# A change to a kernel

A Trainium2 kernel in raw Bass. Each change is traced through the code before it is run; then its result is given, and at the end why.

## The inputs

The reference program's inputs, by name, type and shape:

~~~text
x: float32 [2, 512, 512]
ctx_2048: float32 [2, 1024, 512]
L0_xattn_ln1_w: float32 [512]
L0_xattn_ln1_b: float32 [512]
L0_xattn_ln2_w: float32 [512]
L0_xattn_ln2_b: float32 [512]
L0_xattn_maa_x: float32 [512]
L0_xattn_maa_w1: float32 [512, 160]
L0_xattn_maa_w2: float32 [5, 32, 512]
L0_xattn_maa_stack: float32 [1, 5, 512]
L0_xattn_time_decay: float32 [512]
L0_xattn_td_w1: float32 [512, 64]
L0_xattn_td_w2: float32 [64, 512]
L0_xattn_u: float32 [32, 16, 1]
L0_xattn_Wr: float32 [512, 512]
L0_xattn_Wk: float32 [512, 512]
L0_xattn_Wv: float32 [512, 512]
L0_xattn_Wg: float32 [512, 512]
L0_xattn_Wo: float32 [512, 512]
L0_xattn_gn_w: float32 [512]
L0_xattn_gn_b: float32 [512]
L0_xattn_ffn_maa_k: float32 [512]
L0_xattn_ffn_maa_r: float32 [512]
L0_xattn_Wfk: float32 [512, 512]
L0_xattn_Wfr: float32 [512, 512]
L0_xattn_Wfv: float32 [512, 512]
L1_xattn_ln1_w: float32 [512]
L1_xattn_ln1_b: float32 [512]
L1_xattn_ln2_w: float32 [512]
L1_xattn_ln2_b: float32 [512]
L1_xattn_maa_x: float32 [512]
L1_xattn_maa_w: float32 [512]
L1_xattn_maa_k: float32 [512]
L1_xattn_maa_v: float32 [512]
L1_xattn_maa_r: float32 [512]
L1_xattn_maa_g: float32 [512]
L1_xattn_maa_w1: float32 [512, 160]
L1_xattn_maa_w2: float32 [5, 32, 512]
L1_xattn_time_decay: float32 [512]
L1_xattn_decay_w1: float32 [512, 64]
L1_xattn_decay_w2: float32 [64, 512]
L1_xattn_faaaa: float32 [32, 16, 1]
L1_xattn_Wr: float32 [512, 512]
L1_xattn_Wk: float32 [512, 512]
L1_xattn_Wv: float32 [512, 512]
L1_xattn_Wg: float32 [512, 512]
L1_xattn_Wo: float32 [512, 512]
L1_xattn_gn_w: float32 [512]
L1_xattn_gn_b: float32 [512]
L1_xattn_fmaa_k: float32 [512]
L1_xattn_fmaa_r: float32 [512]
L1_xattn_fWk: float32 [512, 512]
L1_xattn_fWr: float32 [512, 512]
L1_xattn_fWv: float32 [512, 512]
~~~

## The kernel

This version passes the check below.

~~~python
import concourse.bass as bass
from concourse import mybir
from contextlib import ExitStack
P = 128
E = 512
G = E // P
B = 2
S = 512
NL = 2
HS = 16
T = 128
NT = S // T
C = G * B
BT = B * T
U = C * T
BANK = 512
DM, DD, NF = 32, 64, 5
LEVELS = 7
PAIR_LEVELS = 4
LN_EPS = 1e-5
(V_LN1W, V_LN1B, V_LN2W, V_LN2B, V_MAAX, V_MAA0, V_TD, V_U, V_GNW, V_GNB, V_FK, V_FR) = \
    (0, 1, 2, 3, 4, 5, 10, 11, 12, 13, 14, 15)
NV = 16
F_W, F_K, F_V, F_R, F_G = range(NF)
MXBUF = {F_W: 3, F_K: 0, F_V: 1, F_R: 2, F_G: 3}
ORDER = [PAIR_LEVELS, LEVELS, 5, 6]
VEC_FIRST, VEC_LAYER, VEC_TILE = 41, 12, 68
def build(nc, x_in, vec_in, maa1_in, maa2_in, dec1_in, dec2_in, sq_in, st_in, const_in, out):
    fp32 = mybir.dt.float32
    ALU = mybir.AluOpType
    ACT = mybir.ActivationFunctionType
    AX = mybir.AxisListType
    ctx = ExitStack()
    with ctx:
        def sb(name, shape):
            return ctx.enter_context(nc.sbuf_tensor(name, shape, fp32))
        def ps(name, cols):
            return ctx.enter_context(nc.psum_tensor(name, [P, cols], fp32))
        def sem(name):
            return ctx.enter_context(nc.semaphore(name))
        X = sb("X", [P, G, B, S])
        SQW = ("Wk", "Wv", "Wr", "Wg", "Wo", "Wfk", "Wfr", "Wfv")
        W = {k: sb(k, [P, G, E]) for k in SQW}
        MAA1 = sb("MAA1", [P, G, NF * DM])
        MAA2 = sb("MAA2", [P, E])
        LOWB = sb("LOWB", [P, E])
        MAA2B, DEC2 = LOWB[0:DM, :], LOWB[DD:2 * DD, :]
        DEC1 = sb("DEC1", [P, G, DD])
        VEC = sb("VEC", [P, NL, NV, G])
        CONST = sb("CONST", [P, 3 * P + 3])
        IDENT, HEAD, CHMEAN = (CONST[:, i * P:(i + 1) * P] for i in range(3))
        LMASK, EPS, ZERO = (CONST[:, 3 * P + i:3 * P + i + 1] for i in range(3))
        HEADU = sb("HEADU", [P, G, P])
        CTX0 = sb("CTX0", [P, C * HS + 2 * C])
        XA = sb("XA", [P, G, B, T + 1])
        CARRYA = sb("CARRYA", [P, G, B])
        CARRYC = sb("CARRYC", [P, G, B])
        SX = sb("SX", [P, G, B, T])
        XM = sb("XM", [P, G, B, T])
        SQ = sb("SQ", [P, G, B, T])
        RSTD = sb("RSTD", [P, B, T])
        TH1 = sb("TH1", [P, BT])
        THB = sb("THB", [P, BT])
        TH2, DTH = THB[0:DM, :], THB[DD:2 * DD, :]
        MX = [sb(f"MX{i}", [P, G, B, T]) for i in range(4)]
        RB = [sb(f"RB{i}", [P, U]) for i in range(4)]
        KB = [sb(f"KB{i}", [P, U]) for i in range(3)]
        WT = sb("WT", [P, 2 * U])
        VB = sb("VB", [P, U])
        GT = sb("GT", [P, U])
        OE = sb("OE", [P, U])
        PR = [sb(f"PR{i}", [P, BANK]) for i in range(3)]
        QB = sb("QB", [P, BANK])
        RD = sb("RD", [P, BANK])
        GMEAN = sb("GMEAN", [P, P // HS * C])
        GSTD = sb("GSTD", [P, P // HS * C])
        VT = sb("VT", [P, C, P])
        KT = sb("KT", [P, C, P])
        NST = 3
        ST = [sb(f"ST{i}", [P, C // 2, P]) for i in range(NST)]
        STATE = sb("STATE", [P, C, P])
        PT = ps("PT", 2 * BANK)
        PM = ps("PM", 2 * BANK)
        PO = ps("PO", 2 * BANK)
        EX = [ps(f"EX{i}", BANK) for i in range(2)]
        WOFF = [2 * U - (2 * U >> i) for i in range(LEVELS + 1)]
        def wt(i):
            return WT[:, WOFF[i]:WOFF[i] + (U >> i)]
        def halves(ap, m):
            v = ap.rearrange("p (k h t) -> p k h t", h=2, t=m)
            return v[:, :, 0, :], v[:, :, 1, :]
        def pairs(ap):
            v = ap.rearrange("p (k h) -> p k h", h=2)
            return v[:, :, 0], v[:, :, 1]
        def flat(t):
            return t[:, :, :, :].rearrange("p g b t -> p (g b t)")
        CHUNKS = [(-1, 0, BANK), (-1, BANK, BANK)]
        for i in range(PAIR_LEVELS):
            m = 1 << i
            nb = BANK // (m * m)
            CHUNKS += [(i, k, nb) for k in range(0, U // (2 * m), nb)]
        NCH = len(CHUNKS)
        BUFFER = [c % 3 if c < 6 else (c - 3) % 5 for c in range(NCH)]
        FORMER = [max((b for b in range(c) if BUFFER[b] == BUFFER[c]), default=None) for c in range(NCH)]
        CH_END = {i: max(n for n, c in enumerate(CHUNKS) if c[0] == i) + 1 for i in range(-1, PAIR_LEVELS)}
        TURNS = []
        for i in ORDER:
            for q in range(1 if i == LEVELS else T // (2 << i)):
                TURNS += [(i, q, h) for h in range(2)]
        NTURN = len(TURNS)
        APPLIED = [sum(u[0] != LEVELS for u in TURNS[:t + 1]) for t in range(NTURN)]
        NAPPLY = APPLIED[-1]
        FIRST_TURN = [[u[0] for u in TURNS].index(i) for i in ORDER]
        AHEAD = 12
        MIX_AFTER_PRODUCT = [12, 15]
        MIX_AFTER_SUM = [10, 12]
        MIX_AFTER_USE = [9, 11]
        MIX_AFTER_TURN = {1: F_V, 5: F_R, 9: F_G}
        DECAY_AFTER_TURN = 3
        KEY_AFTER_TURN = {10: 0, 11: 1, 13: 2}
        NEXT_K_AT = 12
        SCALE4_AT = 11
        EARLY = CH_END[2]
        KT_AFTER_TURN = {1: 1, 5: 2, 9: 3}
        PR += [flat(XM)[:, h * BANK:(h + 1) * BANK] for h in range(2)]
        KTS = [flat(SQ), KT[:, :, :].rearrange("p c t -> p (c t)")]
        FGATE = flat(MX[2])
        def kt_rows(j, c):
            return KTS[j % 2][:, c * P:(c + 1) * P]
        def half_rows(t, h):
            return t[:, h * (C // 2):(h + 1) * (C // 2), :].rearrange("p c t -> p (c t)")
        names = """const_loaded x_first x_rest vec_loaded low_loaded out_stored
            vec_order act_order
            mean_a centred_a squared_a var_a std_a
            mean_c centred_c squared_c var_c std_c
            xxx_ready hid_ready hid_tanh mix_ready mix_scaled mixed
            dhid_ready dhid_tanh k_ready v_ready r_ready g_ready dec_ready
            k_copied v_copied r_copied g_done decay_done
            scaled halves_copied product_ready pairs_summed pairs_used part_ready pairs_joined
            vt_ready vt_copied kt_ready kt_copied kv_ready kv_masked carry_used applied state_done
            wkv_summed gcentred gsquared gvar_ready gstd gnormed gback gweighted gated
            normed_a weighted_a left_cleared
            wo_ready x1_ready fk_in fr_in fk_ready fk_relu fk_squared fr_ready fr_gate fv_ready ffn_gated tiles_done""".split()
        s = {k: sem(k) for k in names}
        w_loaded = {k: sem("loaded_" + k) for k in SQW}
        block = ctx.enter_context(nc.Block())
        def tiles(eng, tile):
            for l in range(NL):
                after = l + 1 if l + 1 < NL else None
                with eng.Fori(0, NT - 2) as tau:
                    tile(l * NT + tau, l, tau, l, l, False, (tau + 2) * T)
                tile(l * NT + NT - 2, l, NT - 2, l, after, True, 0)
                tile(l * NT + NT - 1, l, NT - 1, after, after, False, T)
        @block.sync
        def _(sp):
            def low(l):
                sp.dma_start(MAA1[:, :, :], maa1_in[l]).then_inc(s["low_loaded"], 16)
                sp.dma_start(MAA2[:, :], maa2_in[l, 0:P, :]).then_inc(s["low_loaded"], 16)
                sp.dma_start(MAA2B, maa2_in[l, P:P + DM, :]).then_inc(s["low_loaded"], 16)
                sp.dma_start(DEC1[:, :, :], dec1_in[l]).then_inc(s["low_loaded"], 16)
                sp.dma_start(DEC2, dec2_in[l]).then_inc(s["low_loaded"], 16)
            sp.dma_start(X[:, :, :, 0:T], x_in[:, :, :, 0:T]).then_inc(s["x_first"], 16)
            sp.dma_start(CONST[:, :], const_in).then_inc(s["const_loaded"], 16)
            sp.dma_start(CTX0[:, :], st_in[:, :]).then_inc(s["const_loaded"], 16)
            sp.dma_start(VEC[:, :, :, :], vec_in).then_inc(s["vec_loaded"], 16)
            low(0)
            for j, k in enumerate(SQW):
                sp.dma_start(W[k][:, :, :], sq_in[0, j]).then_inc(w_loaded[k], 16)
                if k == "Wg":
                    sp.dma_start(X[:, :, :, T:S], x_in[:, :, :, T:S]).then_inc(s["x_rest"], 16)
            for l in range(1, NL):
                sp.wait_ge(s["mix_ready"], l * NT * 2 * NF)
                sp.wait_ge(s["dhid_ready"], l * NT)
                sp.wait_ge(s["dec_ready"], l * NT)
                low(l)
                for j, k in enumerate(SQW):
                    sp.wait_ge(s[dict(Wk="k_ready", Wv="v_ready", Wr="r_ready", Wg="g_ready", Wo="wo_ready",
                                      Wfk="fk_ready", Wfr="fr_ready", Wfv="fv_ready")[k]], l * NT)
                    sp.dma_start(W[k][:, :, :], sq_in[l, j]).then_inc(w_loaded[k], 16)
            for tau in range(NT):
                sp.wait_ge(s["tiles_done"], (NL - 1) * NT + tau + 2)
                sp.dma_start(out[:, :, :, tau * T:(tau + 1) * T], X[:, :, :, tau * T:(tau + 1) * T]).then_inc(s["out_stored"], 16)
            sp.wait_ge(s["out_stored"], 16 * NT)
        @block.gpsimd
        def _(pool):
            def add_mix(m, f):
                pool.wait_ge(s["mix_scaled"], m * 2 * NF + 2 * f + 2)
                mx = MX[MXBUF[f]]
                nc.gpsimd.tensor_tensor(mx[:, :, :, :], mx[:, :, :, :], XA[:, :, :, 1:T + 1], ALU.add).then_inc(s["mixed"], 1)
            def first_products(m, nxt, lo, hi):
                pool.wait_ge(s["k_copied"], m + 1)
                pool.wait_ge(s["r_copied"], m + 1)
                products(m, nxt, lo, hi)
            def products(n, nxt, lo, hi):
                for c in range(lo, hi):
                    i, k0, nb = CHUNKS[c]
                    if i >= 1 and c == CH_END[i - 1]:
                        pool.wait_ge(s["scaled"], n * LEVELS + i)
                        pool.wait_ge(s["halves_copied"], n * 2 * LEVELS + 2 * i)
                    if c == 6 and nxt:
                        pool.wait_ge(s["weighted_a"], n + 2)
                    elif c == 6:
                        pool.wait_ge(s["fk_in"], n)
                    if FORMER[c] is not None:
                        pool.wait_ge(s["pairs_summed"], n * NCH + FORMER[c] + 1)
                    o = PR[BUFFER[c]]
                    if i < 0:
                        nc.gpsimd.tensor_tensor(o[:, :], RB[0][:, k0:k0 + nb], KB[0][:, k0:k0 + nb], ALU.mult).then_inc(s["product_ready"], 1)
                    else:
                        h = 1 << i
                        r = halves(RB[i % 4][:, :], h)[1][:, k0:k0 + nb, :]
                        k = halves(KB[i % 3][:, :], h)[0][:, k0:k0 + nb, :]
                        shape = [P, nb, h, h]
                        nc.gpsimd.tensor_tensor(o[:, :].rearrange("p (k t s) -> p k t s", t=h, s=h),
                                                r.unsqueeze(3).broadcast_to(shape), k.unsqueeze(2).broadcast_to(shape),
                                                ALU.mult).then_inc(s["product_ready"], 1)
            def tile(n, l, tau, ln, lp, opens, t0p):
                m, p = n + 1, n + 2
                at = AHEAD
                for f, upto in enumerate(MIX_AFTER_PRODUCT):
                    products(n, ln is not None, at, upto)
                    at = upto
                    if ln is not None:
                        add_mix(m, f)
                products(n, ln is not None, at, NCH)
                pool.wait_ge(s["part_ready"], n + 1)
                o = halves(OE[:, :], 1 << (PAIR_LEVELS - 1))[1]
                nc.gpsimd.tensor_tensor(o, o, RD[:, :].rearrange("p (k t) -> p k t", t=1 << (PAIR_LEVELS - 1)), ALU.add).then_inc(s["pairs_joined"], 1)
                if ln is not None:
                    for f in range(len(MIX_AFTER_PRODUCT), NF):
                        add_mix(m, f)
                if ln is not None:
                    first_products(m, lp is not None, 0, AHEAD)
                pool.wait_ge(s["ffn_gated"], n + 1)
                xn = X[:, :, :, bass.ds(tau * T, T)].rearrange("p g b t -> p (g b) t")
                nc.gpsimd.tensor_tensor(xn, xn, FGATE.rearrange("p (c t) -> p c t", c=C), ALU.add).then_inc(s["tiles_done"], 1)
            for f in range(NF):
                add_mix(0, f)
            first_products(0, True, 0, AHEAD)
            tiles(pool, tile)
        @block.scalar
        def _(act):
            def square_centred(m, k):
                act.wait_ge(s["centred_" + k], m + 1)
                nc.scalar.activation(flat(SQ), flat(XM), ACT.Square).then_inc(s["squared_" + k], 1)
            def deviation(m, k, var):
                act.wait_ge(s["var_" + k], m + 1)
                nc.scalar.activation(RSTD[:, :, :], var.rearrange("p (b t) -> p b t", b=B), ACT.Sqrt, bias=EPS).then_inc(s["std_" + k], 1)
            def weight_a(m, l):
                act.wait_ge(s["normed_a"], m + 1)
                for g in range(G):
                    last = nc.scalar.activation(XA[:, g, :, 1:T + 1], XM[:, g, :, :], ACT.Identity,
                                                scale=VEC[:, l, V_LN1W, g:g + 1], bias=VEC[:, l, V_LN1B, g:g + 1])
                last.then_inc(s["weighted_a"], 1)
            def hidden_tanh(m):
                act.wait_ge(s["hid_ready"], m + 1)
                nc.scalar.activation(TH1[:, :], PM[:, 0:BT], ACT.Tanh)
                nc.scalar.activation(TH2, PM[0:DM, BT:2 * BT], ACT.Tanh).then_inc(s["hid_tanh"], 1)
            def decay_hidden_tanh(m):
                act.wait_ge(s["dhid_ready"], m + 1)
                nc.scalar.activation(DTH, PM[DD:2 * DD, 0:BT], ACT.Tanh).then_inc(s["dhid_tanh"], 1)
            def take_k(m):
                act.wait_ge(s["k_ready"], m + 1)
                nc.scalar.activation(KB[0][:, :], PT[:, :], ACT.Copy).then_inc(s["k_copied"], 1)
            def take_decay(m, l):
                act.wait_ge(s["dec_ready"], m + 1)
                for g in range(G):
                    nc.scalar.activation(WT[:, g * BT:(g + 1) * BT], PM[:, g * BT:(g + 1) * BT], ACT.Exp,
                                         bias=VEC[:, l, V_TD, g:g + 1]).then_inc(s["act_order"], 1)
                act.wait_ge(s["act_order"], (m + 1) * G)
                nc.scalar.activation(wt(0), wt(0), ACT.Exp, scale=-1.0).then_inc(s["decay_done"], 1)
            def take_v(m):
                act.wait_ge(s["v_ready"], m + 1)
                nc.scalar.activation(VB[:, :], PT[:, :], ACT.Copy).then_inc(s["v_copied"], 1)
            def take_r(m):
                act.wait_ge(s["r_ready"], m + 1)
                nc.scalar.activation(RB[0][:, :], PM[:, :], ACT.Copy).then_inc(s["r_copied"], 1)
            def take_gate(m):
                act.wait_ge(s["g_ready"], m + 1)
                nc.scalar.activation(GT[:, :], PT[:, :], ACT.Silu).then_inc(s["g_done"], 1)
            def copy_halves(n, i):
                h = 1 << i
                if i == 0:
                    act.wait_ge(s["r_copied"], n + 1)
                else:
                    act.wait_ge(s["scaled"], n * LEVELS + i)
                    act.wait_ge(s["halves_copied"], n * 2 * LEVELS + 2 * i)
                if 0 <= i - 2 < PAIR_LEVELS:
                    act.wait_ge(s["product_ready"], n * NCH + CH_END[i - 2])
                if i == PAIR_LEVELS + 1:
                    r = halves(RB[PAIR_LEVELS % 4][:, :], 1 << PAIR_LEVELS)[0]
                    nc.scalar.activation(r, ZERO.unsqueeze(2).broadcast_to([P, U >> (PAIR_LEVELS + 1), 1 << PAIR_LEVELS]), ACT.Copy).then_inc(s["left_cleared"], 1)
                if i == 6:
                    act.wait_ge(s["kt_ready"], n * 2 * len(ORDER) + 2)
                nc.scalar.activation(halves(RB[(i + 1) % 4][:, :], h)[0], halves(RB[i % 4][:, :], h)[0], ACT.Copy).then_inc(s["halves_copied"], 1)
                nc.scalar.activation(halves(KB[(i + 1) % 3][:, :], h)[1], halves(KB[i % 3][:, :], h)[1], ACT.Copy).then_inc(s["halves_copied"], 1)
            def take_vt(n):
                for h in range(2):
                    act.wait_ge(s["vt_ready"], n * 2 + h + 1)
                    nc.scalar.activation(half_rows(VT, h), PT[:, h * BANK:(h + 1) * BANK], ACT.Copy).then_inc(s["vt_copied"], 1)
            def take_kt(n, j):
                scale = LMASK if ORDER[j] == 4 else 1.0
                if j > 1:
                    act.wait_ge(s["kv_ready"], n * NTURN + FIRST_TURN[j - 1])
                for h in range(2):
                    act.wait_ge(s["kt_ready"], n * 2 * len(ORDER) + 2 * j + h + 1)
                    nc.scalar.activation(KTS[j % 2][:, h * BANK:(h + 1) * BANK], PT[:, h * BANK:(h + 1) * BANK], ACT.Copy, scale=scale).then_inc(s["kt_copied"], 1)
            def tile(n, l, tau, ln, lp, opens, t0p):
                m, p = n + 1, n + 2
                nxt = ln is not None
                copy_halves(n, 4)
                take_kt(n, 0)
                copy_halves(n, 5)
                copy_halves(n, 6)
                take_kt(n, 1)
                if nxt:
                    decay_hidden_tanh(m)
                for j in range(2, len(ORDER)):
                    take_kt(n, j)
                act.wait_ge(s["gcentred"], n + 1)
                nc.scalar.activation(flat(SQ), flat(XM), ACT.Square).then_inc(s["gsquared"], 1)
                if nxt:
                    take_k(m)
                act.wait_ge(s["gvar_ready"], n + 1)
                nc.scalar.activation(GSTD[:, :], GSTD[:, :], ACT.Sqrt, bias=EPS, scale=1.0 / HS).then_inc(s["gstd"], 1)
                if nxt:
                    take_decay(m, ln)
                act.wait_ge(s["gback"], n + 1)
                for g in range(G):
                    last = nc.scalar.activation(flat(XM)[:, g * BT:(g + 1) * BT], PO[:, g * BT:(g + 1) * BT], ACT.Identity,
                                                scale=VEC[:, l, V_GNW, g:g + 1], bias=VEC[:, l, V_GNB, g:g + 1])
                last.then_inc(s["gweighted"], 1)
                if nxt:
                    take_v(m)
                    take_r(m)
                    copy_halves(m, 0)
                square_centred(n, "c")
                if nxt:
                    copy_halves(m, 1)
                deviation(n, "c", EX[1][:, 0:BT])
                if nxt:
                    take_gate(m)
                if lp is not None:
                    square_centred(p, "a")
                ffn = KTS[1]
                act.wait_ge(s["fk_ready"], n + 1)
                nc.scalar.activation(ffn, PO[:, :], ACT.Relu).then_inc(s["fk_relu"], 1)
                if lp is not None:
                    deviation(p, "a", PM[:, BANK:BANK + BT])
                act.wait_ge(s["fk_relu"], n + 1)
                nc.scalar.activation(ffn, ffn, ACT.Square).then_inc(s["fk_squared"], 1)
                if lp is not None:
                    weight_a(p, lp)
                if nxt:
                    copy_halves(m, 2)
                act.wait_ge(s["fr_ready"], n + 1)
                nc.scalar.activation(FGATE, PM[:, :], ACT.Sigmoid).then_inc(s["fr_gate"], 1)
                if nxt:
                    take_vt(m)
                    copy_halves(m, 3)
                if lp is not None:
                    hidden_tanh(p)
            act.wait_ge(s["const_loaded"], 32)
            act.wait_ge(s["vec_loaded"], 16)
            square_centred(0, "a")
            deviation(0, "a", PM[:, BANK:BANK + BT])
            weight_a(0, 0)
            hidden_tanh(0)
            decay_hidden_tanh(0)
            take_k(0)
            take_decay(0, 0)
            take_v(0)
            take_r(0)
            copy_halves(0, 0)
            take_gate(0)
            square_centred(1, "a")
            copy_halves(0, 1)
            deviation(1, "a", PM[:, BANK:BANK + BT])
            weight_a(1, 0)
            copy_halves(0, 2)
            take_vt(0)
            copy_halves(0, 3)
            hidden_tanh(1)
            tiles(act, tile)
        @block.tensor
        def _(pe):
            HALVES = (range(0, G // 2), range(G // 2, G))
            def square(out_ps, w, rhs, done, groups=range(G)):
                for go in groups:
                    for gi in range(G):
                        last = nc.tensor.matmul(out_ps[:, go * BT:(go + 1) * BT], w[:, gi, go * P:(go + 1) * P],
                                                rhs[:, gi * BT:(gi + 1) * BT], start=(gi == 0), stop=(gi == G - 1))
                if G - 1 in groups:
                    last.then_inc(done, 1)
            def channel_mean(out_ps, rhs, done):
                for g in range(G):
                    last = nc.tensor.matmul(out_ps, CHMEAN, rhs(g), start=(g == 0), stop=(g == G - 1))
                last.then_inc(done, 1)
            def mean_a(m, t0):
                channel_mean(PM[:, 0:BT], lambda g: X[:, g, :, bass.ds(t0, T)], s["mean_a"])
            def squared_mean(m, k, out_ps):
                pe.wait_ge(s["squared_" + k], m + 1)
                channel_mean(out_ps, lambda g: flat(SQ)[:, g * BT:(g + 1) * BT], s["var_" + k])
            def hidden(m, l):
                pe.wait_ge(s["low_loaded"], (l + 1) * 5 * 16)
                pe.wait_ge(s["xxx_ready"], m + 1)
                xxx = flat(MX[0])
                for g in range(G):
                    nc.tensor.matmul(PM[:, 0:BT], MAA1[:, g, 0:P], xxx[:, g * BT:(g + 1) * BT], start=(g == 0), stop=(g == G - 1))
                for g in range(G):
                    last = nc.tensor.matmul(PM[0:DM, BT:2 * BT], MAA1[:, g, P:P + DM], xxx[:, g * BT:(g + 1) * BT],
                                            start=(g == 0), stop=(g == G - 1))
                last.then_inc(s["hid_ready"], 1)
            def mix(m, f):
                w2, th = (MAA2[DM * f:DM * f + DM, :], TH1[DM * f:DM * f + DM, :]) if f < 4 else (MAA2B, TH2)
                for h in range(2):
                    if f == F_W:
                        pe.wait_ge(s["hid_tanh"], m + 1)
                    else:
                        pe.wait_ge(s["mix_scaled"], m * 2 * NF + 2 * (f - 1) + h + 1)
                    if f == F_R:
                        pe.wait_ge(s["dhid_tanh"], m + 1)
                    for g in (2 * h, 2 * h + 1):
                        last = nc.tensor.matmul(PM[:, g * BT:(g + 1) * BT], w2[:, g * P:(g + 1) * P], th, start=True, stop=True)
                    last.then_inc(s["mix_ready"], 1)
            def decay_hidden(m):
                pe.wait_ge(s["mixed"], m * NF + F_W + 1)
                pe.wait_ge(s["mix_scaled"], m * 2 * NF + 2 * F_V + 1)
                x = flat(MX[MXBUF[F_W]])
                for g in range(G):
                    last = nc.tensor.matmul(PM[DD:2 * DD, 0:BT], DEC1[:, g, :], x[:, g * BT:(g + 1) * BT], start=(g == 0), stop=(g == G - 1))
                last.then_inc(s["dhid_ready"], 1)
            def project(m, l, f, name, out_ps, done, groups=range(G)):
                pe.wait_ge(w_loaded[name], (l + 1) * 16)
                pe.wait_ge(s["mixed"], m * NF + f + 1)
                square(out_ps, W[name], flat(MX[MXBUF[f]]), s[done], groups)
            def decay(m):
                pe.wait_ge(s["mixed"], (m + 1) * NF)
                for g in range(G):
                    last = nc.tensor.matmul(PM[:, g * BT:(g + 1) * BT], DEC2[:, g * P:(g + 1) * P], DTH, start=True, stop=True)
                last.then_inc(s["dec_ready"], 1)
            def transposes(src, h, done):
                for c in range(h * (C // 2), (h + 1) * (C // 2)):
                    last = nc.tensor.transpose(PT[:, c * P:(c + 1) * P], src[:, c * T:(c + 1) * T], IDENT)
                last.then_inc(done, 1)
            def turn_v(m):
                pe.wait_ge(s["v_copied"], m + 1)
                pe.wait_ge(s["g_done"], m + 1)
                for h in range(2):
                    transposes(VB, h, s["vt_ready"])
            def sum_pairs(n, lo, hi):
                for c in range(lo, hi):
                    i = CHUNKS[c][0]
                    pe.wait_ge(s["product_ready"], n * NCH + c + 1)
                    if c >= 2:
                        pe.wait_ge(s["pairs_used"], n * NCH + c - 1)
                    if i < 0:
                        for j in range(2):
                            last = nc.tensor.matmul(EX[c % 2][:, j * BT:(j + 1) * BT], HEADU[:, 2 * c + j, :],
                                                    PR[BUFFER[c]][:, j * BT:(j + 1) * BT], start=True, stop=True)
                    else:
                        last = nc.tensor.matmul(EX[c % 2][:, :], HEAD, PR[BUFFER[c]][:, :], start=True, stop=True)
                    last.then_inc(s["pairs_summed"], 1)
            def kv(n, t):
                i, q, h = TURNS[t]
                w = 1 << i
                lo, wide = (0, P) if i == LEVELS else (2 * w * q, max(w, DM))
                if t >= 2:
                    pe.wait_ge(s["kv_masked"], n * NTURN + t - 1)
                for j in range(C // 2):
                    c = h * (C // 2) + j
                    last = nc.tensor.matmul(EX[(NCH + t) % 2][:, j * P:(j + 1) * P], kt_rows(ORDER.index(i), c)[lo:lo + wide, :], VT[lo:lo + wide, c, :],
                                            start=True, stop=True)
                last.then_inc(s["kv_ready"], 1)
            def apply(n, t):
                i, q, h = TURNS[t]
                if i == LEVELS:
                    return
                w = 1 << i
                lo, wide = (2 * w * q, 2 * w) if w < DM else (2 * w * q + w, w)
                pe.wait_ge(s["kv_masked"], n * NTURN + t + 1)
                if t == 0:
                    pe.wait_ge(s["left_cleared"], n + 1)
                for j in range(C // 2):
                    c = h * (C // 2) + j
                    last = nc.tensor.matmul(PO[lo:lo + wide, c * P:(c + 1) * P], RB[i % 4][:, c * T + lo:c * T + lo + wide], ST[t % NST][:, j, :],
                                            start=False, stop=False, skip_group_check=True)
                last.then_inc(s["applied"], 1)
            def tile(n, l, tau, ln, lp, opens, t0p):
                m, p = n + 1, n + 2
                nxt = ln is not None
                at = EARLY
                for f, upto in enumerate(MIX_AFTER_SUM):
                    sum_pairs(n, at, upto)
                    at = upto
                    if nxt:
                        mix(m, f)
                sum_pairs(n, at, NEXT_K_AT)
                for h in range(2):
                    pe.wait_ge(s["scaled"], n * LEVELS + 4)
                    pe.wait_ge(s["halves_copied"], n * 2 * LEVELS + 8)
                    pe.wait_ge(s["vt_copied"], n * 2 + h + 1)
                    transposes(KB[4 % 3], h, s["kt_ready"])
                sum_pairs(n, NEXT_K_AT, NCH)
                pe.wait_ge(s["tiles_done"], n + 1)
                pe.wait_ge(s["scaled"], (n + 1) * LEVELS)
                pe.wait_ge(s["halves_copied"], (n + 1) * 2 * LEVELS)
                for c in range(C):
                    last = nc.tensor.matmul(PO[:, c * P:(c + 1) * P], RB[LEVELS % 4][:, c * T:(c + 1) * T], STATE[:, c, :],
                                            start=(c % (C // 2) == 0), stop=False, skip_group_check=True)
                last.then_inc(s["carry_used"], 1)
                for t in range(NTURN):
                    if t < 2:
                        pe.wait_ge(s["pairs_used"], (n + 1) * NCH - 1 + t)
                    j = ORDER.index(TURNS[t][0])
                    if t - FIRST_TURN[j] < 2:
                        pe.wait_ge(s["kt_copied"], n * 2 * len(ORDER) + 2 * j + t - FIRST_TURN[j] + 1)
                    kv(n, t)
                    if t in KT_AFTER_TURN:
                        jn = KT_AFTER_TURN[t]
                        for h in range(2):
                            pe.wait_ge(s["kt_copied"], n * 2 * len(ORDER) + 2 * jn)
                            transposes(KB[ORDER[jn] % 3], h, s["kt_ready"])
                    if t >= 2:
                        apply(n, t - 2)
                    if nxt and t in MIX_AFTER_TURN:
                        mix(m, MIX_AFTER_TURN[t])
                    if nxt and t == DECAY_AFTER_TURN:
                        decay_hidden(m)
                    if nxt and t in KEY_AFTER_TURN:
                        pe.wait_ge(s["kt_copied"], (n + 1) * 2 * len(ORDER))
                        project(m, ln, F_K, "Wk", PT, "k_ready", (KEY_AFTER_TURN[t],))
                apply(n, NTURN - 2)
                apply(n, NTURN - 1)
                pe.wait_ge(s["pairs_joined"], n + 1)
                for c in range(C):
                    last = nc.tensor.matmul(PO[:, c * P:(c + 1) * P], OE[:, c * T:(c + 1) * T], IDENT,
                                            start=False, stop=True, skip_group_check=True)
                last.then_inc(s["wkv_summed"], 1)
                if nxt:
                    project(m, ln, F_K, "Wk", PT, "k_ready", range(len(KEY_AFTER_TURN), G))
                    decay(m)
                    pe.wait_ge(s["k_copied"], m + 1)
                    project(m, ln, F_V, "Wv", PT, "v_ready")
                pe.wait_ge(s["gnormed"], n + 1)
                for c in range(C):
                    last = nc.tensor.transpose(PO[:, c * T:(c + 1) * T], flat(XM)[:, c * P:(c + 1) * P], IDENT)
                last.then_inc(s["gback"], 1)
                if nxt:
                    pe.wait_ge(s["decay_done"], m + 1)
                    project(m, ln, F_R, "Wr", PM, "r_ready", HALVES[0])
                pe.wait_ge(s["gated"], n + 1)
                pe.wait_ge(w_loaded["Wo"], (l + 1) * 16)
                square(PO, W["Wo"], flat(XM), s["wo_ready"])
                if nxt:
                    project(m, ln, F_R, "Wr", PM, "r_ready", HALVES[1])
                pe.wait_ge(s["x1_ready"], n + 1)
                channel_mean(EX[0][:, 0:BT], lambda g: X[:, g, :, bass.ds(tau * T, T)], s["mean_c"])
                if nxt:
                    pe.wait_ge(s["v_copied"], m + 1)
                    project(m, ln, F_G, "Wg", PT, "g_ready", HALVES[0])
                squared_mean(n, "c", EX[1][:, 0:BT])
                if nxt:
                    project(m, ln, F_G, "Wg", PT, "g_ready", HALVES[1])
                    pe.wait_ge(s["r_copied"], m + 1)
                if lp is not None:
                    mean_a(p, t0p)
                if nxt:
                    pe.wait_ge(s["state_done"], m + ln + 1)
                    pe.wait_ge(s["std_c"], n + 1)
                    sum_pairs(m, 0, 2)
                pe.wait_ge(s["fk_in"], n + 1)
                pe.wait_ge(w_loaded["Wfk"], (l + 1) * 16)
                square(PO, W["Wfk"], flat(MX[0]), s["fk_ready"], HALVES[0])
                if nxt:
                    sum_pairs(m, 2, 4)
                square(PO, W["Wfk"], flat(MX[0]), s["fk_ready"], HALVES[1])
                if lp is not None:
                    squared_mean(p, "a", PM[:, BANK:BANK + BT])
                if nxt:
                    sum_pairs(m, 4, 5)
                pe.wait_ge(s["fr_in"], n + 1)
                pe.wait_ge(w_loaded["Wfr"], (l + 1) * 16)
                square(PM, W["Wfr"], flat(MX[1]), s["fr_ready"], HALVES[0])
                if nxt:
                    sum_pairs(m, 5, 6)
                if lp is not None:
                    pe.wait_ge(s["std_a"], p + 1)
                square(PM, W["Wfr"], flat(MX[1]), s["fr_ready"], HALVES[1])
                if nxt:
                    sum_pairs(m, 6, 7)
                    turn_v(m)
                pe.wait_ge(s["fk_squared"], n + 1)
                pe.wait_ge(w_loaded["Wfv"], (l + 1) * 16)
                square(PO, W["Wfv"], KTS[1], s["fv_ready"], HALVES[0])
                if nxt:
                    sum_pairs(m, 7, 8)
                square(PO, W["Wfv"], KTS[1], s["fv_ready"], HALVES[1])
                if lp is not None:
                    pe.wait_ge(s["fr_gate"], n + 1)
                    hidden(p, lp)
                if nxt:
                    sum_pairs(m, 8, EARLY)
            pe.wait_ge(s["const_loaded"], 32)
            pe.wait_ge(s["x_first"], 16)
            mean_a(0, 0)
            squared_mean(0, "a", PM[:, BANK:BANK + BT])
            hidden(0, 0)
            for f in range(NF):
                mix(0, f)
                if f == F_V:
                    decay_hidden(0)
            project(0, 0, F_K, "Wk", PT, "k_ready")
            decay(0)
            pe.wait_ge(s["k_copied"], 1)
            project(0, 0, F_V, "Wv", PT, "v_ready")
            pe.wait_ge(s["decay_done"], 1)
            project(0, 0, F_R, "Wr", PM, "r_ready")
            pe.wait_ge(s["v_copied"], 1)
            project(0, 0, F_G, "Wg", PT, "g_ready")
            pe.wait_ge(s["x_rest"], 16)
            pe.wait_ge(s["r_copied"], 1)
            mean_a(1, T)
            squared_mean(1, "a", PM[:, BANK:BANK + BT])
            pe.wait_ge(s["std_a"], 2)
            pe.wait_ge(s["state_done"], 1)
            sum_pairs(0, 0, 5)
            turn_v(0)
            hidden(1, 0)
            sum_pairs(0, 5, EARLY)
            tiles(pe, tile)
        @block.vector
        def _(dve):
            base, done, skipped = [0], [0], [0]
            def step(ins):
                done[0] += 1
                ins.then_inc(s["vec_order"], 1)
            def settle():
                dve.wait_ge(s["vec_order"], base[0] + done[0])
            def chain(ins):
                step(ins)
                settle()
            def xt(t0):
                return X[:, :, :, bass.ds(t0, T)]
            def centre(m, k, t0, mean_ps):
                dve.wait_ge(s["mean_" + k], m + 1)
                mean = mean_ps.rearrange("p (b t) -> p b t", b=B).unsqueeze(1).broadcast_to([P, G, B, T])
                nc.vector.tensor_tensor(XM[:, :, :, :], xt(t0), mean, ALU.subtract).then_inc(s["centred_" + k], 1)
            def unit_variance(m, k, last):
                dve.wait_ge(s["centred_" + k], m + 1)
                dve.wait_ge(s["squared_" + k], m + 1)
                dve.wait_ge(s["std_" + k], m + 1)
                chain(nc.vector.reciprocal(RSTD[:, :, :], RSTD[:, :, :]))
                last(nc.vector.tensor_tensor(XM[:, :, :, :], XM[:, :, :, :], RSTD[:, :, :].unsqueeze(1).broadcast_to([P, G, B, T]), ALU.mult))
            def difference(history, carry):
                chain(nc.vector.tensor_copy(XA[:, :, :, 0], history))
                step(nc.vector.tensor_copy(carry[:, :, :], XA[:, :, :, T]))
                chain(nc.vector.tensor_tensor(SX[:, :, :, :], XA[:, :, :, 0:T], XA[:, :, :, 1:T + 1], ALU.subtract))
            def toward(dst, l, v, done_sem):
                for g in range(G):
                    last = nc.vector.scalar_tensor_tensor(out=dst[:, g, :, :], in0=SX[:, g, :, :], scalar=VEC[:, l, v, g:g + 1],
                                                          in1=XA[:, g, :, 1:T + 1], op0=ALU.mult, op1=ALU.add)
                    if g < G - 1:
                        step(last)
                last.then_inc(done_sem, 1)
            def unit_variance_a(m):
                unit_variance(m, "a", lambda ins: ins.then_inc(s["normed_a"], 1))
            def difference_a(m, l, first):
                history = CTX0[:, C * HS + C:C * HS + 2 * C].rearrange("p (g b) -> p g b", g=G) if first else CARRYA[:, :, :]
                dve.wait_ge(s["weighted_a"], m + 1)
                difference(history, CARRYA)
                toward(MX[0], l, V_MAAX, s["xxx_ready"])
            def scale_mix(m, l, f):
                mx = MX[MXBUF[f]]
                if f == F_K:
                    dve.wait_ge(s["hid_ready"], m + 1)
                if f == F_G:
                    dve.wait_ge(s["dhid_ready"], m + 1)
                for h in range(2):
                    dve.wait_ge(s["mix_ready"], m * 2 * NF + 2 * f + h + 1)
                    for g in (2 * h, 2 * h + 1):
                        last = nc.vector.scalar_tensor_tensor(out=mx[:, g, :, :], in0=PM[:, g * BT:(g + 1) * BT].rearrange("p (b t) -> p b t", b=B),
                                                              scalar=VEC[:, l, V_MAA0 + f, g:g + 1], in1=SX[:, g, :, :], op0=ALU.add, op1=ALU.mult)
                        if g % 2 == 0:
                            step(last)
                    last.then_inc(s["mix_scaled"], 1)
            def scale_level(n, i):
                h = 1 << i
                wl, wr = pairs(wt(i))
                nk = U // (2 * h)
                if i == 0:
                    dve.wait_ge(s["decay_done"], n + 1)
                    dve.wait_ge(s["k_copied"], n + 1)
                    dve.wait_ge(s["r_copied"], n + 1)
                else:
                    dve.wait_ge(s["scaled"], n * LEVELS + i)
                    dve.wait_ge(s["halves_copied"], n * 2 * LEVELS + 2 * i)
                if 0 <= i - 2 < PAIR_LEVELS:
                    dve.wait_ge(s["product_ready"], n * NCH + CH_END[i - 2])
                if i == 6:
                    dve.wait_ge(s["kt_ready"], n * 2 * len(ORDER) + 2)
                step(nc.vector.tensor_tensor(halves(RB[(i + 1) % 4][:, :], h)[1], halves(RB[i % 4][:, :], h)[1],
                                             wl.unsqueeze(2).broadcast_to([P, nk, h]), ALU.mult))
                step(nc.vector.tensor_tensor(halves(KB[(i + 1) % 3][:, :], h)[0], halves(KB[i % 3][:, :], h)[0],
                                             wr.unsqueeze(2).broadcast_to([P, nk, h]), ALU.mult))
                nc.vector.tensor_tensor(wt(i + 1), wl, wr, ALU.mult).then_inc(s["scaled"], 1)
            def use_pairs(n, lo, hi):
                for c in range(lo, hi):
                    i, k0, nb = CHUNKS[c]
                    dve.wait_ge(s["pairs_summed"], n * NCH + c + 1)
                    if i < 0:
                        nc.vector.tensor_tensor(OE[:, k0:k0 + nb], EX[c % 2][:, :], VB[:, k0:k0 + nb], ALU.mult).then_inc(s["pairs_used"], 1)
                        dve.wait_ge(s["pairs_used"], n * NCH + c + 1)
                        continue
                    h = 1 << i
                    v = halves(VB[:, :], h)[0][:, k0:k0 + nb, :]
                    part = RD[:, :].rearrange("p (k t) -> p k t", t=h)
                    out = QB if h > 1 else RD
                    nc.vector.tensor_tensor(out[:, :].rearrange("p (k t s) -> p k t s", t=h, s=h),
                                            EX[c % 2][:, :].rearrange("p (k t s) -> p k t s", t=h, s=h),
                                            v.unsqueeze(2).broadcast_to([P, nb, h, h]), ALU.mult).then_inc(s["pairs_used"], 1)
                    dve.wait_ge(s["pairs_used"], n * NCH + c + 1)
                    if c + 1 == NCH:
                        nc.vector.tensor_reduce(out=part[:, k0:k0 + nb, :], in_=QB[:, :].rearrange("p (k t s) -> p k t s", t=h, s=h), axis=AX.X, op=ALU.add).then_inc(s["part_ready"], 1)
                        continue
                    if h > 1:
                        chain(nc.vector.tensor_reduce(out=part[:, k0:k0 + nb, :], in_=QB[:, :].rearrange("p (k t s) -> p k t s", t=h, s=h), axis=AX.X, op=ALU.add))
                    if c + 1 == CH_END[i]:
                        o = halves(OE[:, :], h)[1]
                        chain(nc.vector.tensor_tensor(o, o, part, ALU.add))
            def first_pairs(m, ln, lo, hi):
                dve.wait_ge(s["state_done"], m + ln + 1)
                dve.wait_ge(s["v_copied"], m + 1)
                use_pairs(m, lo, hi)
            def start_layer(l):
                before = done[0]
                st = CTX0[:, 0:C * HS].rearrange("p (c j) -> p c j", c=C).unsqueeze(2).broadcast_to([P, C, P // HS, HS])
                hd = HEAD.rearrange("p (h j) -> p h j", j=HS)
                for c in range(C):
                    step(nc.vector.tensor_tensor(STATE[:, c, :].rearrange("p (h j) -> p h j", j=HS), st[:, c, :, :], hd, ALU.mult))
                for g in range(G):
                    last = nc.vector.tensor_scalar(HEADU[:, g, :], HEAD, VEC[:, l, V_U, g:g + 1], None, ALU.mult)
                    if g < G - 1:
                        step(last)
                last.then_inc(s["state_done"], 1)
                assert done[0] - before == VEC_LAYER - 1, [done[0] - before]
            def start_history():
                step(nc.vector.tensor_copy(CARRYC[:, :, :], CTX0[:, C * HS:C * HS + C].rearrange("p (g b) -> p g b", g=G)))
            def tile(n, l, tau, ln, lp, opens, t0p):
                m, p = n + 1, n + 2
                nxt = ln is not None
                first = VEC_FIRST + (l + 1) * VEC_LAYER - skipped[0]
                base[0], done[0] = first + n * VEC_TILE, 0
                at = EARLY
                for f, upto in enumerate(MIX_AFTER_USE):
                    use_pairs(n, at, upto)
                    at = upto
                    if nxt:
                        scale_mix(m, ln, f)
                use_pairs(n, at, SCALE4_AT)
                scale_level(n, 4)
                use_pairs(n, SCALE4_AT, NCH - 3)
                scale_level(n, 5)
                use_pairs(n, NCH - 3, NCH - 2)
                scale_level(n, 6)
                use_pairs(n, NCH - 2, NCH)
                dve.wait_ge(s["tiles_done"], n + 1)
                hmask = HEAD.unsqueeze(1).broadcast_to([P, C // 2, P])
                for t, (i, q, h) in enumerate(TURNS):
                    dve.wait_ge(s["kv_ready"], n * NTURN + t + 1)
                    if t >= NST:
                        dve.wait_ge(s["applied"], n * NAPPLY + APPLIED[t - NST])
                    nc.vector.tensor_tensor(ST[t % NST][:, :, :], EX[(NCH + t) % 2][:, :].rearrange("p (c j) -> p c j", c=C // 2), hmask, ALU.mult).then_inc(s["kv_masked"], 1)
                    if i == LEVELS:
                        rows = STATE[:, h * (C // 2):(h + 1) * (C // 2), :]
                        dec = wt(LEVELS)[:, h * (C // 2):(h + 1) * (C // 2)].unsqueeze(2).broadcast_to([P, C // 2, P])
                        dve.wait_ge(s["carry_used"], n + 1)
                        dve.wait_ge(s["scaled"], (n + 1) * LEVELS)
                        chain(nc.vector.tensor_tensor(rows, rows, dec, ALU.mult))
                        dve.wait_ge(s["kv_masked"], n * NTURN + t + 1)
                        last = nc.vector.tensor_tensor(rows, rows, ST[t % NST][:, :, :], ALU.add)
                        if h == 0:
                            chain(last)
                        else:
                            last.then_inc(s["state_done"], 1)
                            dve.wait_ge(s["state_done"], n + l + 2)
                    if nxt and t in MIX_AFTER_TURN:
                        scale_mix(m, ln, MIX_AFTER_TURN[t])
                dve.wait_ge(s["wkv_summed"], n + 1)
                heads = [P, C * (P // HS), HS]
                wkv = PO[:, :].rearrange("p (h j) -> p h j", j=HS)
                chain(nc.vector.tensor_reduce(out=GMEAN[:, :], in_=wkv, axis=AX.X, op=ALU.add))
                chain(nc.vector.tensor_scalar(GMEAN[:, :], GMEAN[:, :], 1.0 / HS, None, ALU.mult))
                nc.vector.tensor_tensor(flat(XM).rearrange("p (h j) -> p h j", j=HS), wkv, GMEAN[:, :].unsqueeze(2).broadcast_to(heads),
                                        ALU.subtract).then_inc(s["gcentred"], 1)
                dve.wait_ge(s["gsquared"], n + 1)
                nc.vector.tensor_reduce(out=GSTD[:, :], in_=flat(SQ).rearrange("p (h j) -> p h j", j=HS), axis=AX.X, op=ALU.add).then_inc(s["gvar_ready"], 1)
                dve.wait_ge(s["gstd"], n + 1)
                chain(nc.vector.reciprocal(GSTD[:, :], GSTD[:, :]))
                dve.wait_ge(s["gcentred"], n + 1)
                nc.vector.tensor_tensor(flat(XM).rearrange("p (h j) -> p h j", j=HS), flat(XM).rearrange("p (h j) -> p h j", j=HS),
                                        GSTD[:, :].unsqueeze(2).broadcast_to(heads), ALU.mult).then_inc(s["gnormed"], 1)
                if nxt and ln != l:
                    start_layer(ln)
                dve.wait_ge(s["gweighted"], n + 1)
                nc.vector.tensor_tensor(flat(XM), flat(XM), GT[:, :], ALU.mult).then_inc(s["gated"], 1)
                dve.wait_ge(s["wo_ready"], n + 1)
                xn = xt(tau * T)
                nc.vector.tensor_tensor(xn, xn, PO[:, :].rearrange("p (g b t) -> p g b t", g=G, b=B), ALU.add).then_inc(s["x1_ready"], 1)
                dve.wait_ge(s["x1_ready"], n + 1)
                centre(n, "c", tau * T, EX[0][:, 0:BT])
                if nxt:
                    scale_level(m, 0)
                    scale_level(m, 1)
                if nxt:
                    dve.wait_ge(s["mixed"], (m + 1) * NF)
                unit_variance(n, "c", chain)
                for g in range(G):
                    step(nc.vector.tensor_scalar(XA[:, g, :, 1:T + 1], XM[:, g, :, :], VEC[:, l, V_LN2W, g:g + 1], VEC[:, l, V_LN2B, g:g + 1], ALU.mult, ALU.add))
                settle()
                difference(CARRYC[:, :, :], CARRYC)
                if nxt:
                    dve.wait_ge(s["v_ready"], m + 1)
                toward(MX[0], l, V_FK, s["fk_in"])
                if lp is not None:
                    centre(p, "a", t0p, PM[:, 0:BT])
                if nxt and ln != l:
                    start_history()
                if nxt:
                    first_pairs(m, ln, 0, 1)
                toward(MX[1], l, V_FR, s["fr_in"])
                if nxt:
                    first_pairs(m, ln, 1, 4)
                if lp is not None:
                    unit_variance_a(p)
                if nxt:
                    first_pairs(m, ln, 4, 5)
                if lp is not None:
                    dve.wait_ge(s["fk_ready"], n + 1)
                    difference_a(p, lp, opens)
                if nxt:
                    scale_level(m, 2)
                    first_pairs(m, ln, 5, 7)
                    scale_level(m, 3)
                    first_pairs(m, ln, 7, 8)
                dve.wait_ge(s["fr_gate"], n + 1)
                dve.wait_ge(s["fv_ready"], n + 1)
                nc.vector.tensor_tensor(FGATE, FGATE, PO[:, :], ALU.mult).then_inc(s["ffn_gated"], 1)
                if nxt:
                    first_pairs(m, ln, 8, EARLY)
                if lp is not None:
                    assert done[0] - (VEC_LAYER if ln != l else 0) == VEC_TILE, done
                else:
                    skipped[0] += VEC_TILE - done[0]
            nc.vector.memset(RD[:, 0:1], 0.0).then_inc(s["tiles_done"], 1)
            dve.wait_ge(s["const_loaded"], 32)
            dve.wait_ge(s["vec_loaded"], 16)
            dve.wait_ge(s["x_first"], 16)
            centre(0, "a", 0, PM[:, 0:BT])
            start_layer(0)
            start_history()
            unit_variance_a(0)
            difference_a(0, 0, True)
            for f in range(NF):
                scale_mix(0, 0, f)
            dve.wait_ge(s["x_rest"], 16)
            centre(1, "a", T, PM[:, 0:BT])
            scale_level(0, 0)
            scale_level(0, 1)
            unit_variance_a(1)
            first_pairs(0, 0, 0, 2)
            dve.wait_ge(s["mixed"], NF)
            dve.wait_ge(s["k_ready"], 1)
            difference_a(1, 0, False)
            first_pairs(0, 0, 2, 5)
            scale_level(0, 2)
            first_pairs(0, 0, 5, 7)
            scale_level(0, 3)
            first_pairs(0, 0, 7, EARLY)
            assert done[0] - VEC_LAYER == VEC_FIRST, done
            tiles(dve, tile)
_VECS = [("ln1_w",) * 2, ("ln1_b",) * 2, ("ln2_w",) * 2, ("ln2_b",) * 2, ("maa_x",) * 2,
         (1, "maa_w"), (0, "maa_k"), (2, "maa_v"), (3, "maa_r"), (4, "maa_g"),
         ("time_decay",) * 2, ("u", "faaaa"), ("gn_w",) * 2, ("gn_b",) * 2, ("ffn_maa_k", "fmaa_k"), ("ffn_maa_r", "fmaa_r")]
_SQUARES = [("Wk", "Wk"), ("Wv", "Wv"), ("Wr", "Wr"), ("Wg", "Wg"), ("Wo", "Wo"), ("Wfk", "fWk"), ("Wfr", "fWr"), ("Wfv", "fWv")]
def kernel(**inputs):
    import numpy as np
    import concourse.bacc as bacc
    from concourse.bass_utils import run_bass_kernel_spmd
    a = {k: np.asarray(v) for k, v in inputs.items()}
    def chan(v):
        v = np.moveaxis(v, -1, 0)
        return np.ascontiguousarray(np.moveaxis(v.reshape(G, P, *v.shape[1:]), 0, 1))
    x = chan(a["x"])
    vecs = []
    for l, pre in enumerate(("L0_xattn_", "L1_xattn_")):
        cols = []
        for pair in _VECS:
            if isinstance(pair[0], int):
                cols.append(a["L0_xattn_maa_stack"][0, pair[0]] if l == 0 else a[pre + pair[1]])
            else:
                cols.append(a[pre + pair[l]].reshape(E))
        vecs.append(np.stack([chan(c) for c in cols], axis=1))
    order0 = [1, 0, 2, 3, 4]
    w1 = [a["L0_xattn_maa_w1"].reshape(E, NF, DM)[:, order0].reshape(E, NF * DM), a["L1_xattn_maa_w1"]]
    w2 = [a["L0_xattn_maa_w2"][order0].reshape(NF * DM, E), a["L1_xattn_maa_w2"].reshape(NF * DM, E)]
    maa1 = np.stack([w.reshape(G, P, NF * DM).transpose(1, 0, 2) for w in w1])
    maa2 = np.stack(w2)
    dec1 = np.stack([a[k].reshape(G, P, DD).transpose(1, 0, 2) for k in ("L0_xattn_td_w1", "L1_xattn_decay_w1")])
    dec2 = np.stack([a[k] for k in ("L0_xattn_td_w2", "L1_xattn_decay_w2")])
    squares = np.stack([np.stack([a[pre + pair[l]].T.reshape(G, P, E).transpose(1, 0, 2) for pair in _SQUARES])
                        for l, pre in enumerate(("L0_xattn_", "L1_xattn_"))])
    ctx_rows = a["ctx_2048"][:, 0:2 + HS]
    wkv = ctx_rows[:, 2:].reshape(B, G, P, HS).transpose(2, 1, 0, 3).reshape(P, C * HS)
    shift = [chan(ctx_rows[:, r]).reshape(P, C) for r in (0, 1)]
    st = np.concatenate([wkv] + shift, axis=1)
    head = np.kron(np.eye(P // HS, dtype=np.float32), np.ones((HS, HS), np.float32))
    row = np.arange(P)
    const = np.concatenate([np.eye(P, dtype=np.float32), head, np.full((P, P), 1.0 / E, np.float32),
                            (row % 32 < 16).astype(np.float32)[:, None], np.full((P, 1), LN_EPS, np.float32), np.zeros((P, 1), np.float32)], axis=1)
    arrays = {"x": x, "vec": np.stack(vecs, axis=1), "maa1": maa1, "maa2": maa2, "dec1": dec1, "dec2": dec2,
              "squares": squares, "st": st, "const": const}
    arrays = {k: np.ascontiguousarray(v) for k, v in arrays.items()}
    nc = bacc.Bacc("TRN2", target_bir_lowering=False, num_devices=1)
    args = [nc.dram_tensor(k, v.shape, mybir.dt.from_np(v.dtype), kind="ExternalInput").ap() for k, v in arrays.items()]
    args.append(nc.dram_tensor("y", x.shape, mybir.dt.float32, kind="ExternalOutput").ap())
    build(nc, *args)
    r = run_bass_kernel_spmd(nc, [arrays], core_ids=[0])
    y = r.results[0]["y"]
    return np.ascontiguousarray(y.transpose(2, 3, 1, 0).reshape(B, S, E))
~~~

## The check

Each version is built for the chip and then run in the instruction-level simulator with its race detector on. The run must end, and the outputs must be finite and agree with the reference within bounds. A version can fail by a data race, a semaphore race, a deadlock, NaN or inf, wrong values, a read of memory that it has not written, or a refusal by the build. The simulator fills memory that was never written with NaN and refuses most reads of bytes that still belong to an earlier tile.

## Change 1, to the kernel above

~~~diff
--- before.py
+++ after.py
@@ -118,8 +118,8 @@
         MIX_AFTER_TURN = {1: F_V, 5: F_R, 9: F_G}
         DECAY_AFTER_TURN = 3
         KEY_AFTER_TURN = {10: 0, 11: 1, 13: 2}
-        NEXT_K_AT = 12
-        SCALE4_AT = 11
+        NEXT_K_AT = 13
+        SCALE4_AT = 12
         EARLY = CH_END[2]
         KT_AFTER_TURN = {1: 1, 5: 2, 9: 3}
         PR += [flat(XM)[:, h * BANK:(h + 1) * BANK] for h in range(2)]
~~~

### Trace

1. The diff has one hunk with two constants.
 - `NEXT_K_AT` 12 → 13: on the tensor queue, moves where the two level-4 key transposes (KB[1] into PT, `kt_ready`) sit among the pair sums (PR, EX, `pairs_summed`).
 - `SCALE4_AT` 11 → 12: on the vector queue, moves `scale_level(n, 4)` (RB[1], KB[2], wt(5), `scaled`) past one more pair use (EX, QB, RD, `pairs_used`, `vec_order`).

2. The chunk table. U = 8·128 = 1024. Level −1 gives 2 chunks, levels 0 to 3 give 1, 2, 4 and 8, so NCH = 17 and CH_END is {−1:2, 0:3, 1:5, 2:9, 3:17}; EARLY = 9. BUFFER for chunks 6 to 16 is 3,4,0,1,2,3,4,0,1,2,3. Chunk 12 uses PR[4], FORMER 7, and EX[0]; chunk 11 uses EX[1].

3. Tensor order. Before: sums 9, mix 0, sums 10–11, mix 1, an empty range, transposes, sums 12–16. After: sum 12 comes before the transposes, then 13–16. Every chunk is still summed once, so `pairs_summed` keeps its numbering.

4. Can sum 12 block before the transposes? It waits `product_ready` 17n+13 and `pairs_used` 17n+11. On gpsimd, `products(12,12)` is empty, `add_mix(m,0)` waits `mix_scaled` 10m+2, then product 12 waits `pairs_summed` 17n+8. Mix 0 was issued before sum 10, and the vector queue runs `scale_mix(m, 0)` first, since `use_pairs(9,9)` is empty. `pairs_used` 17n+11 means chunks 0–10 used; `use_pairs(9,11)` precedes `scale_mix(m,1)` and needs only sums 9 and 10. No term depends on `kt_ready`. Sum 12 therefore proceeds.

5. Vector order. After: use 9–10, `scale_mix` 1, use 11, level 4, use 12–13, level 5, use 14, level 6, use 15–16. Use 11 waits `pairs_summed` 17n+12, and sum 11 is issued before mix 1, whose result the queue has already consumed. That closes use 11.

6. Does delaying level 4 hold up something that use 11 needs? `scale_level(n,4)` raises `scaled` to 7n+5, which ACT's `copy_halves(n,5)` awaits. The transposes ask for `scaled` 7n+4 and `halves_copied` 14n+8, both from level 3 in the preceding tile or prologue. Products 13–16 read RB[3] and KB[0], and await summed counts up to chunk 11. None of these wait on level 4, so there is no cycle here.

7. Level 5 waits `product_ready` 17n+17, before use 14. Products 15 and 16 sit behind `add_mix(m,1)`, fed by `scale_mix(m,1)`, and need `pairs_summed` 17n+11 and 17n+12. Sums 10 and 11 are early, so this is met. Its `halves_copied` 14n+10 comes from `copy_halves(n,4)`, first in ACT's tile and ahead of `take_kt`.

8. Level 6 waits `kt_ready` 8n+2, protecting KB[1], which it overwrites while the transposes read it. The transposes follow sum 12, already shown live, and `vt_copied` 2n+1 and 2n+2 come from ACT's preceding `take_vt`. Use 14 before it needs sum 14, which needs use 12; use 12 precedes level 5. ACT's `copy_halves(n,6)` has the same `kt_ready` guard.

9. Do the moved accesses race? Sum 12 overwrites EX[0] only after chunk 10's use has counted. Use 12 waits its sum. The transposes write PT, while chunk 12 writes EX; their tensors differ. PT's former reader is gated by `vt_copied` per half. Level 4 writes RB[1] and KB[2], whose product readers are covered by `product_ready` 17n+9 and copies by the 7n+4 and 14n+8 waits. Use 11 touches EX, VB, QB and RD only, disjoint from level 4.

10. Could `vec_order` go wrong? The two steps of level 4 now follow chunk 11's chained reduction instead of preceding it. `settle` uses the running `done[0]`, so the thresholds follow issue order and the per-tile total stays 68, satisfying the assertion. QB's write in chunk 12 follows chunk 11's settled reduction; the page on VectorE in the Trainium skill says same-engine read-after-write needs a semaphore, and the `pairs_used` wait supplies it before each reduction.

11. The last tile (`nxt` false) drops the mixes here: products 12–16 run directly, sums 9–12 follow, then transposes. The first tile, n = 0, has identical waits, its prologue ending at EARLY.

12. Weighing: only issue positions moved, with all counts unchanged. The riskiest access is the later transpose read of KB[1] against level 6, closed by `if i == 6: dve.wait_ge(s["kt_ready"], n * 2 * len(ORDER) + 2)` and its ACT twin. A pass is forecast.

Verdict before the run: it passes the check (chance of passing: 96 in 100).

### Result

The version passed the check.

## Why change 1 passed

A near version failed with a data race:

~~~text
PsumBankConflict: PSUM bank conflict (core 0): DVE READ(EX0) and the earlier PE WRITE(EX0) both use PSUM bank 6, partitions 0-31, and nothing orders them: the earlier instruction is PE instruction #164 and engine DVE is only synchronized with PE instructions through #155.
Prior Instruction I-1665 :  PE Matmult wait:S[pairs_used]>=R[PE_tmp_1594] out=[dt.float32@EX0_set:[[512, 128], [1, 512]]] in=[dt.float32@XM_set+512:[[1024, 128], [1, 512]], dt.float32@CONST_set+128:[[387, 128], [1, 128]]] start_tensor_calc=True stop_tensor_calc=True tile_size=(128, 128) tile_position=(0, 0)  update:S[pairs_summed]++1
[cut]
~~~

From that version to this one:

~~~diff
--- before.py
+++ after.py
@@ -114,11 +114,11 @@
         AHEAD = 12
         MIX_AFTER_PRODUCT = [12, 15]
-        MIX_AFTER_SUM = [11, 13]
+        MIX_AFTER_SUM = [10, 12]
         MIX_AFTER_USE = [9, 11]
         MIX_AFTER_TURN = {1: F_V, 5: F_R, 9: F_G}
         DECAY_AFTER_TURN = 3
         KEY_AFTER_TURN = {10: 0, 11: 1, 13: 2}
-        NEXT_K_AT = 12
-        SCALE4_AT = 11
+        NEXT_K_AT = 13
+        SCALE4_AT = 12
         EARLY = CH_END[2]
         KT_AFTER_TURN = {1: 1, 5: 2, 9: 3}
~~~

The easiest thing to break is the split of the tensor queue's pair sums. After the mixes, `at` holds the last entry of `MIX_AFTER_SUM`. Then come `sum_pairs(n, at, NEXT_K_AT)`, the transposes and `sum_pairs(n, NEXT_K_AT, NCH)`. Here `at` is 12 and `NEXT_K_AT` is 13, so the sums are 9, 10–11, 12 and 13–16: each chunk once.

The near version has `MIX_AFTER_SUM = [11, 13]` and `NEXT_K_AT = 12`. The middle range (13, 12) is empty, and the last call starts again at 12, so chunk 12 is summed twice. The message fits: PE #164 writes EX0 from `XM_set+512`, which is PR[4], chunk 12's buffer. Eight transposes lie between it and #155, likely the last matmul of mix 1, which the vector queue had waited for.

The DVE read is likely chunk 12's use. Its `dve.wait_ge(s["pairs_summed"], n * NCH + c + 1)` was already met by the first sum, so nothing orders it with the second. The rule comes from the code: the ranges must tile 9 to 16, since `pairs_summed` counts sums without naming chunks. The message shows the bank conflict that follows.

The trace in hindsight. The forecast was right. Step 3 decided it: "Every chunk is still summed once" follows from the two range calls with 12 and 13. Steps 4 to 8 recount correctly: sum 12's 17n+13 and 17n+11, level 5's 17n+17, level 6's 8n+2, and none of their sources waits on level 4 or on anything after it in the vector queue; the source of 8n+2 is the moved transposes themselves, which now queue behind sum 12. Step 12 ranked KB[1] as riskiest, while the near run shows the range split to be the sensitive place. The result settles the doubts of steps 4 to 8 on deadlock and of step 9 on races for the simulator; the chip is not run. No step rested on left-out lines.

To carry over. When a change moves a split point between consecutive range loops that feed a counting semaphore, list the ranges end to end and check that none starts below where the previous one stopped, since a repeated chunk meets the next wait early.
